# A change to a kernel

A Trainium2 kernel in raw Bass. Each change is traced through the code before it is run; then its result is given, and at the end why.

## The inputs

From the reference program:

~~~python
kernel_name = 'mk_xattn_ffn_d4_seqx_r8_9ecff3'
~~~

The reference program's inputs, by name, type and shape:

~~~text
x: float32 [16, 64, 128]
ctx_1024: float32 [16, 64, 128]
fside_1x16xSxS2_0: float32 [1, 16, 64, 64]
mask_BxS2_if0: int32 [16, 64]
mask_Bx1xSxS2_ik1: int32 [16, 1, 64, 64]
L0_xattn_Wq: float32 [128, 128]
L0_xattn_bq: float32 [128]
L0_xattn_Wk: float32 [128, 128]
L0_xattn_bk: float32 [128]
L0_xattn_Wv: float32 [128, 128]
L0_xattn_bv: float32 [128]
L0_xattn_Wo: float32 [128, 128]
L0_xattn_bo: float32 [128]
L0_ffn_gate_w: float32 [128, 8]
L0_ffn_gate_b: float32 [8]
L0_ffn_rw1: float32 [8, 128, 256]
L0_ffn_rb1: float32 [8, 256]
L0_ffn_rw2: float32 [8, 128, 256]
L0_ffn_rb2: float32 [8, 256]
L0_ffn_rw3: float32 [8, 256, 128]
L0_ffn_rb3: float32 [8, 128]
L0_ffn_sw1: float32 [2, 128, 256]
L0_ffn_sb1: float32 [2, 256]
L0_ffn_sw2: float32 [2, 128, 256]
L0_ffn_sb2: float32 [2, 256]
L0_ffn_sw3: float32 [2, 256, 128]
L0_ffn_sb3: float32 [2, 128]
L1_xattn_wqg: float32 [128]
L1_xattn_bqg: float32 [128]
L1_xattn_wkg: float32 [128]
L1_xattn_bkg: float32 [128]
L1_xattn_wvg: float32 [128]
L1_xattn_bvg: float32 [128]
L1_xattn_wql: float32 [128]
L1_xattn_bql: float32 [128]
L1_xattn_wkl: float32 [128]
L1_xattn_bkl: float32 [128]
L1_xattn_wvl: float32 [128]
L1_xattn_bvl: float32 [128]
L1_xattn_wp: float32 [128]
L1_xattn_bp: float32 [128]
L1_ffn_weight_q: int8 [128, 128]
L1_ffn_weight_scale: float32 [128]
L1_ffn_bias: float32 [128]
L2_xattn_Wk: float32 [128, 128]
L2_xattn_bk: float32 [128]
L2_xattn_Wv: float32 [128, 128]
L2_xattn_bv: float32 [128]
L2_xattn_Wq: float32 [128, 128]
L2_xattn_bq: float32 [128]
L2_xattn_Woff: float32 [80, 128]
L2_xattn_boff: float32 [80]
L2_xattn_Wo: float32 [128, 128]
L2_xattn_bo: float32 [128]
L2_ffn_scores: float32 [512, 8]
L2_ffn_expert_weights: float32 [512, 2]
L2_ffn_expert_indices: int32 [512, 2]
L2_ffn_w1: float32 [8, 128, 512]
L2_ffn_w2: float32 [8, 512, 128]
L2_ffn_bias: float32 [128]
L3_xattn_W_q: float32 [128, 128]
L3_xattn_b_q: float32 [128]
L3_xattn_W_k: float32 [128, 128]
L3_xattn_b_k: float32 [128]
L3_xattn_W_v: float32 [128, 128]
L3_xattn_b_v: float32 [128]
L3_xattn_W_o: float32 [128, 128]
L3_xattn_b_o: float32 [128]
L3_ffn_w_gate: float32 [384, 128]
L3_ffn_w_up: float32 [384, 128]
L3_ffn_w_down: float32 [128, 384]
~~~

## The kernel

This version passes the check below. Parts that the changes do not touch are left out, as marked.

~~~python
from contextlib import ExitStack
import numpy as np
import concourse.bass as bass
from concourse import mybir
P = 128
B, S, D = 16, 64, 128
T = B * S
NT = T // P
H, HD = 16, 8
NK = 5
NE, NSH, TOPK, FH = 8, 2, 2, 256
T2 = 512
# ... lines 13 to 80 left out
def build(nc, A, out):
    ctx = ExitStack()
    with ctx:
# ... lines 84 to 102 left out
        v4 = sb("v4", [P, B * 8 * 32])
# ... lines 104 to 114 left out
        dve_chain, pool_chain = sem("dve_chain"), sem("pool_chain")
# ... lines 116 to 132 left out
        x_done = sem("x_done")
# ... lines 134 to 167 left out
        cleared = sem("cleared")
# ... lines 169 to 174 left out
        def stay_busy(pe, count, bank):
            for _ in range(count):
                PE.matmul(ps[:, bank, 0:256], ident, const[:, 0:256], start=True, stop=True)
        n_sub, n_fm = [0], [0]
        stat_ready, std_ready, tr_ready = sem("var"), sem("std"), sem("hT")
        shift_ready, h_first, h_rest = sem("shift"), sem("h_first"), sem("h_rest")
# ... lines 181 to 184 left out
        def layernorm(feature_major=True, between=None):
            n = n_sub[0]
            n_sub[0] += 1
            nf = n_fm[0]
            @block.vector
            def _(dve):
# ... lines 191 to 204 left out
                for j in range(ON_DVE):
                    ins = V.tensor_scalar(h_tm[:, j, :], x_tm[:, j, :], mv[:, j, 0:1], rstd[:, j:j + 1],
                                          ALU.subtract, ALU.mult)
                    if j == 3:
                        ins.then_inc(h_first, 1)
                ins.then_inc(h_rest, 1)
            @block.scalar
            def _(act):
# ... lines 213 to 221 left out
                ins.then_inc(h_rest, 1)
# ... lines 223 to 229 left out
            if feature_major:
                @block.tensor
                def _(pe):
                    if n == 0:
                        pe.wait_ge(const_in, 16)
                    for k in range(2):
                        if k == 0:
                            pe.wait_ge(h_first, n + 1)
                        else:
                            pe.wait_ge(h_rest, 2 * n + 2)
# ... lines 240 to 247 left out
        def wait_h_tm(eng):
            eng.wait_ge(h_first, n_sub[0])
            eng.wait_ge(h_rest, 2 * n_sub[0])
# ... lines 251 to 355 left out
        def attention(n, layer, wq, wo, bo, prepared, masked, bm_ready=None):
# ... lines 357 to 373 left out
            if masked:
                @block.tensor
                def _(pe):
                    pe.wait_ge(x_done, n)
# ... lines 378 to 492 left out
            def _(dve):
# ... lines 494 to 553 left out
                V.sem_inc(x_done, 1)
# ... lines 555 to 631 left out
        def moe0(n):
# ... lines 633 to 744 left out
            def _(dve):
# ... lines 746 to 792 left out
                V.sem_inc(x_done, 1)
# ... lines 794 to 841 left out
        def _(pool):
            pool.wait_ge(rest_in, REST)
            G.tensor_copy(picks_b[:].rearrange("p a b -> p (a b)"), l2buf[:, 0:26 * P]).then_inc(picks_ok, 1)
            pool.wait_ge(x_done, 1)
# ... lines 846 to 900 left out
        def channel_attention(n):
# ... lines 902 to 911 left out
            def _(pe):
# ... lines 913 to 922 left out
                stay_busy(pe, 5, 7)
            layernorm(feature_major=False)
            @block.tensor
            def _(pe):
# ... lines 927 to 936 left out
                for i in range(2):
                    pe.wait_ge(e_ok, i + 1)
                    stay_busy(pe, 3, 5)
                pe.wait_ge(turned, 1)
                stay_busy(pe, 4, 5)
# ... lines 942 to 954 left out
            def _(dve):
# ... lines 956 to 980 left out
                    all_stats(range(4 * k, 4 * k + 4))
                V.sem_inc(x_done, 1)
            @block.scalar
            def _(act):
                for b in range(2):
                    act.wait_ge(bias_ps, b + 1)
                    AC.activation(qb[:, NT * b:NT * b + NT].rearrange("p m s e -> p (m s e)"), ps[:, 2 + b, :], ACT.Copy)\
                        .then_inc(bias_sb, 1)
                for i in range(2):
                    act.wait_ge(sub_ok, i + 1)
                    AC.activation(at[:, i], at[:, i], ACT.Exp, scale=float(D) ** -0.5).then_inc(e_ok, 1)
                keys_values_l2_blocks(act, (0, 1), 6)
        channel_attention(2)
        wq8b = sb("wq8b", [P, P], BF16)
        ident_b = sb("ident_b", [P, P], BF16)
        l3_keys = (sem("L3_k_ps"), sem("L3_k_sb"))
        def int8_linear(n):
            s = lambda name: sem(f"int8_{name}")
            xq_ok, xT_ps, xT_ok, y_ps = s("x"), s("xT_ps"), s("xT"), s("y")
            am = arena[:, 0:8]
            xs = arena[:, 8:16]
            inv = arena[:, 16:24]
            t = arena[:, 1024:2048].rearrange("p (j c) -> p j c", j=NT)
            y = arena[:, 2048:3072].rearrange("p (j c) -> p j c", j=NT)
            xq = arena[:, 3072:3584].bitcast(BF16).rearrange("p (j c) -> p j c", j=NT)
            xT = arena[:, 3584:4096].bitcast(BF16)
            weight_banks = ((6, 0, 4), (7, 4, 8), (5, 8, 9))
            layernorm(feature_major=False)
            norm = n_sub[0]
            @block.vector
            def _(dve):
                dve.wait_ge(rest_in, REST)
                V.tensor_copy(wq8b[:], wq8[:])
                V.tensor_copy(ident_b[:], ident)
                wait_h_tm(dve)
                dve_link(V.tensor_reduce(am, h_tm[:], AX.X, ALU.max, apply_absolute_value=True))
                dve_link(V.tensor_scalar(xs, am, 1e-6, 1.0 / 127.0, ALU.max, ALU.mult))
                dve_link(V.reciprocal(inv, xs))
                dve_link(V.tensor_tensor(t, h_tm[:], over(inv, 2, D), ALU.mult))
                dve_link(V.tensor_scalar(t, t, MAGIC, -MAGIC, ALU.add, ALU.add))
                V.tensor_scalar(xq, t, -128.0, 127.0, ALU.max, ALU.min).then_inc(xq_ok, 1)
                dve_link(V.tensor_tensor(x_tm[:], x_tm[:], over(row("L1_ffn_bias"), 1, NT), ALU.add))
                for k in range(2):
                    r = slice(4 * k, 4 * k + 4)
                    dve.wait_ge(y_ps, k + 1)
                    dve_link(V.tensor_tensor(y[:, r], ps[:, 2 + k, :].rearrange("p (j c) -> p j c", j=4),
                                             over(xs[:, r], 2, D), ALU.mult))
                    dve_link(V.tensor_tensor(y[:, r], y[:, r], over(row("L1_ffn_weight_scale"), 1, 4), ALU.mult))
                    dve_link(V.tensor_tensor(x_tm[:, r], x_tm[:, r], y[:, r], ALU.add))
                    all_stats(range(4 * k, 4 * k + 4))
                V.sem_inc(x_done, 1)
            @block.tensor
            def _(pe):
                tp = ps[:, 4, :].bitcast(BF16)
                pe.wait_ge(chan_added, 2)
                keys_values_l2(pe, (2, 3), 0)
                pe.wait_ge(chan_added, 4)
                stay_busy(pe, 2, 5)
                pe.wait_ge(std_ready, norm)
                stay_busy(pe, 4, 5)
                pe.wait_ge(h_first, norm)
                stay_busy(pe, 7, 5)
                pe.wait_ge(xq_ok, 1)
                for j in range(NT):
                    ins = PE.transpose(tp[:, P * j:P * j + P], xq[:, j], ident_b[:])
                ins.then_inc(xT_ps, 1)
                pe.wait_ge(xT_ok, 1)
                for k in range(2):
                    for j in range(4):
                        i = 4 * k + j
                        ins = PE.matmul(ps[:, 2 + k, P * j:P * j + P], xT[:, P * i:P * i + P], wq8b[:],
                                        start=True, stop=True)
                    ins.then_inc(y_ps, 1)
                pe.wait_ge(wq_ok, 1)
                for k, (bank, c0, c1) in enumerate(weight_banks):
                    for c in range(c0, c1):
                        ins = PE.transpose(ps[:, bank, P * (c - c0):P * (c - c0) + P], wn[:, c, :], ident)
                    ins.then_inc(wT_ps, 1)
                pe.wait_ge(kv_ok, 8)
# ... lines 1060 to 1068 stand in the diff
                act.wait_ge(xT_ps, 1)
                AC.activation(xT, ps[:, 4, :].bitcast(BF16), ACT.Copy).then_inc(xT_ok, 1)
                for k, (bank, c0, c1) in enumerate(weight_banks):
                    act.wait_ge(wT_ps, k + 1)
                    AC.activation(wT[:, c0:c1, :].rearrange("p c k -> p (c k)"), ps[:, bank, 0:P * (c1 - c0)], ACT.Copy)\
                        .then_inc(wT_ok, 1)
        int8_linear(3)
        def deformable(n):
            s = lambda name: sem(f"def_{name}")
            q_ps, q_sb, qt_ps, qt_ok, qx_ok = s("q_ps"), s("q_sb"), s("qt_ps"), s("qt"), s("qx")
            off_ps, parts_ok, parts1_ok, mv_ps, ix_ok = s("off_ps"), s("parts0"), s("parts1"), s("moved_ps"), s("ix")
            bc_ps, half_ok, ramp_ok, near_ok = s("bc_ps"), s("half"), s("ramp"), s("near")
            smp_ps, smp_ok, turned = s("sampled_ps"), s("sampled"), s("turned")
            cx_ok = s("ctx_sb")
            v_ok, prod_ok, sc_ok, e_ok, p_ok, c_ok, cT_ps, cT_ok, y_ps = (
                s("sv"), s("prod"), s("scores"), s("exp"), s("weights"), s("ctx"), s("ctxT_ps"), s("ctxT"), s("y"))
            off_sb, edge_ps, edge_ok = s("off_sb"), s("edge_ps"), s("edge")
            kvc = kexp[:].rearrange("p (j h m) -> p j h m", j=NT, h=H)
            hats = arena[:].rearrange("p (i r c) -> p i r c", i=2, r=20)
            qt = v4[:, 64:1088].rearrange("p (i h b d) -> p i h b d", i=4, h=H, b=2)
            cxn = v4[:, 1088:2112].rearrange("p (i g c) -> p i g c", i=4, g=4)
            cx = l2buf[:, 2560:3584].rearrange("p (i b c) -> p i b c", i=4, b=2)
            smp = l2buf[:, 2560:3840].rearrange("p (i k c) -> p i k c", i=2, k=NK)
            prod = v4[:, 2112:2752].rearrange("p (i r c) -> p i r c", i=2, c=16)
            sc = v4[:, 2752:2752 + 320].rearrange("p (i r b) -> p i r b", i=2, b=2)
            mx = v4[:, 3072:3104]
            rs = v4[:, 3104:3136]
            warm = v4[:, 0:1]
            edge = h_tm[:].rearrange("p j d -> p (j d)")[:, 0:640].rearrange("p (g i c) -> p g i c", g=4, i=4)
            spread_rows = const[:, C_SPREAD:C_SPREAD + 16 * NK]
            spare = ctx_tm[:].rearrange("p j d -> p (j d)")
            off = [l2buf[:, 5632:6144], spare[:, 0:512]]
            t1 = [l2buf[:, 6144:6656], spare[:, 512:1024]]
            parts = [v.bitcast(BF16).rearrange("p (i c) -> p i c", i=3) for v in (l2buf[:, 3840:4608], v4[:, 3136:3904])]
            ixm = l2buf[:, 4608:5632].bitcast(BF16).rearrange("p (g c) -> p g c", g=4)
            qx = l2buf[:, 0:2560].rearrange("p (i r c) -> p i r c", i=2, c=16)
            sv = l2buf[:, 5632:8192].rearrange("p (i r c) -> p i r c", i=2, c=16)
            turned_ps = ps[:, 6:8, :].rearrange("p k c -> p (k c)")[:, 0:NK * P]
            turned_rows = turned_ps.rearrange("p (r c) -> p r c", c=32)
            units = [(hg, half) for hg in range(4) for half in range(2)]
            one = const[:, C_IOTA + 1:C_IOTA + 2]
            qscale = 1.0 / float(np.sqrt(HD))
            def is_act(c):
                return c in ACT_BLOCKS
            def on_act(m):
                return len(ACT_BLOCKS) * (m // 10) + sum(c <= m % 10 for c in ACT_BLOCKS)
            def on_dve(m):
                return m + 1 - on_act(m)
            layernorm()
            @block.tensor
            def _(pe):
                for k in range(2):
                    wait_h_fm(pe, k)
                    PE.matmul(ps[:, 6 + k, :], mat("L2_xattn_Wq"), h_fm[:, 512 * k:512 * k + 512],
                              start=True, stop=True).then_inc(q_ps, 1)
                pe.wait_ge(q_sb, 2)
                qv = q_fm[:].rearrange("p (j b q) -> p j b q", j=NT, b=2)
                for g in range(2):
                    for b in range(2):
                        ins = PE.matmul(ps[S * b:S * b + S, 2 + g, :], woff[:, g, :], qv[:, :, b, :], start=True, stop=True)
                    ins.then_inc(off_ps, 1)
                pe.wait_ge(l3_keys[1], 2)
                for j in range(NT):
                    for b in range(2):
                        c = (j // 2) * 256 + P * b
                        ins = PE.matmul(ps[S * (j % 2):S * (j % 2) + S, c // 512, c % 512:c % 512 + P],
                                        h_fm[:, P * j + S * b:P * j + S * b + S], mat("L2_xattn_Wq"), start=True, stop=True)
                ins.then_inc(qt_ps, 1)
            MOVES = ((0, slice(0, 256)), (0, slice(256, 512)), (1, slice(0, 512)), (2, slice(0, 512)), (3, slice(0, 512)))
            MOVE_STEPS = (None, 0, 1, 5, 7)
            def move(pe, k):
                hg, c = MOVES[k]
                if k == 3:
                    pe.wait_ge(edge_ok, 1)
                if k >= 1:
                    pe.wait_ge(ix_ok, k)
                    pe.wait_ge(parts1_ok, 1 if hg < 2 else 2)
                for i in range(3):
# ... lines 1147 to 1206 left out
                link(E.tensor_tensor(t, o, parts[g][:, 0, c], ALU.subtract))
                E.tensor_scalar(o, o, S - 0.5, S + 0.5, ALU.max, ALU.min)
                link(E.tensor_copy(parts[g][:, 1, c], t))
                E.tensor_tensor(parts[g][:, 2, c], t, parts[g][:, 1, c], ALU.subtract).then_inc(done, 1)
            NW = 2 * len(units)
            def chunks(w):
                return list(range(5 * (w % 2), 5 * (w % 2) + 5)) if w // 2 + 1 < len(units) else []
            def hat_rows(u, c):
                return hats[:, u % 2, 2 * c:2 * c + 2, :].rearrange("p r c -> p (r c)")
            def weigh(eng, E, link, hg):
                eng.wait_ge(p_ok, hg + 1)
                eng.wait_ge(v_ok, 4 * hg + 4)
                values = sv[:, hg % 2].rearrange("p r (b d) -> p (r b) d", b=2)
                link(E.tensor_tensor(values, values, over(sc[:, hg % 2].rearrange("p r b -> p (r b)"), 2, HD), ALU.mult))
                by_k = sv[:, hg % 2].rearrange("p (i k h) c -> p i k (h c)", i=4, k=NK)
                link(E.tensor_tensor(by_k[:, :, 0:2], by_k[:, :, 0:2], by_k[:, :, 2:4], ALU.add))
                link(E.tensor_tensor(by_k[:, :, 0], by_k[:, :, 0], by_k[:, :, 1], ALU.add))
                E.tensor_tensor(cxn[:, :, hg], by_k[:, :, 0], by_k[:, :, 4], ALU.add).then_inc(c_ok, 1)
            @block.gpsimd
            def _(pool):
                positions(pool, G, pool_link, 0, slice(4, 8), parts1_ok)
                positions(pool, G, pool_link, 1, slice(0, 8), parts1_ok)
                for hg in range(3):
                    weigh(pool, G, pool_link, hg)
            @block.vector
            def _(dve):
                positions(dve, V, dve_link, 0, slice(0, 4), parts_ok)
                dve.wait_ge(qt_ps, 1)
                for c in range(4):
                    src = ps[:, c // 2, 256 * (c % 2):256 * (c % 2) + 256].rearrange("p (b h d) -> p h b d", b=2, h=H)
                    bias = over(row("L2_xattn_bq").rearrange("p (h d) -> p h d", h=H), 2, 2)
                    ins = V.tensor_tensor(qt[:, c], src, bias, ALU.add)
                ins.then_inc(qt_ok, 1)
            @block.tensor
            def _(pe):
                def broadcast(u, c):
                    hg, half = units[u]
                    m = 10 * u + c
                    if m >= 3:
                        if is_act((m - 3) % 10):
                            pe.wait_ge(half_ok, on_act(m - 3))
                        else:
                            pe.wait_ge(near_ok, on_dve(m - 3))
                    for i in range(2):
                        ins = PE.matmul(ps[:, m % 3, 256 * i:256 * i + 256], picks_b[:, 2 * c + i, :],
                                        ixm[:, hg, 256 * half:256 * half + 256], start=True, stop=True)
                    ins.then_inc(bc_ps, 1)
                def sample(w):
                    u, i = w // 2, w % 2
                    hg, half = units[u]
                    pe.wait_ge(near_ok, on_dve(10 * u + 9))
                    pe.wait_ge(ramp_ok, on_act(10 * u + 9))
                    if w >= 1:
                        pe.wait_ge(smp_ok, w)
                    for par in range(2):
                        j = 4 * half + 2 * i + par
                        for hl in range(4):
                            ins = PE.matmul(ps[32 * hl:32 * hl + 32, 4 + par, 0:NK * S], kvc[:, j, 4 * hg + hl, :],
                                            hats[:, u % 2, NK * hl:NK * hl + NK, S * (2 * i + par):S * (2 * i + par) + S],
                                            start=True, stop=True)
                    ins.then_inc(smp_ps, 1)
                def turn(w):
                    pe.wait_ge(smp_ok, w + 1)
                    if w >= 1:
                        pe.wait_ge(prod_ok, w)
                        pe.wait_ge(v_ok, w)
                    for k in range(NK):
                        ins = PE.transpose(turned_ps[:, P * k:P * k + P], smp[:, w % 2, k, :], ident)
                    ins.then_inc(turned, 1)
                pe.wait_ge(off_sb, 2)
                pe.wait_ge(parts_ok, 1)
                move(pe, 0)
                pe.wait_ge(qt_ok, 1)
                pe.wait_ge(ix_ok, 1)
                for c in range(10):
                    broadcast(0, c)
                pe.wait_ge(kv_ok, 8)
                for w in range(NW + 2):
                    if w in MOVE_STEPS[1:]:
# ... lines 1286 to 1291 stand in the diff
                        broadcast(w // 2 + 1, c)
                    if w >= 2:
# ... lines 1294 to 1300 stand in the diff
                    for b in range(2):
                        ins = PE.transpose(ps[:, jp // 2, 256 * (jp % 2) + P * b:256 * (jp % 2) + P * b + P],
                                           cx[:, jp, b, :], ident)
                    if jp % 2 == 1:
                        ins.then_inc(cT_ps, 1)
                for k in range(2):
                    pe.wait_ge(cT_ok, k + 1)
                    for i in range(4):
                        j = 4 * k + i
                        ins = PE.matmul(ps[:, 2 + k, P * i:P * i + P], o_fm[:, P * j:P * j + P], mat("L2_xattn_Wo"),
                                        start=True, stop=True)
                    ins.then_inc(y_ps, 1)
            @block.scalar
            def _(act):
                def spread_q(hg):
                    act.wait_ge(qt_ok, 1)
                    if hg >= 2:
                        act.wait_ge(prod_ok, 4 * (hg - 1))
                    src = over(qt[:, :, 4 * hg:4 * hg + 4].rearrange("p i h b d -> p i (h b d)"), 2, NK)
                    dst = qx[:, hg % 2].rearrange("p (i k h) c -> p i k (h c)", i=4, k=NK)
                    AC.activation(dst, src, ACT.Copy, scale=qscale).then_inc(qx_ok, 1)
                def ramp(u, c):
                    m = 10 * u + c
                    act.wait_ge(bc_ps, m + 1)
                    if u >= 2:
                        act.wait_ge(smp_ps, 2 * (u - 1))
                    AC.activation(hat_rows(u, c), ps[:, m % 3, :], ACT.Relu).then_inc(half_ok, 1)
                def other_side(u, c):
                    m = 10 * u + c
                    act.wait_ge(half_ok, on_act(m))
                    AC.activation(hat_rows(u, c), hat_rows(u, c), ACT.Relu, bias=one, scale=-1.0).then_inc(ramp_ok, 1)
                def exponentials(hg):
                    act.wait_ge(sc_ok, hg + 1)
                    AC.activation(sc[:, hg % 2], sc[:, hg % 2], ACT.Exp).then_inc(e_ok, 1)
                def to_sbuf(w):
                    act.wait_ge(smp_ps, w + 1)
                    if w >= 2:
                        act.wait_ge(turned, w - 1)
                    AC.activation(smp[:, w % 2].rearrange("p k (b q) -> p b k q", b=2),
                                  ps[:, 4:6, 0:NK * S].rearrange("p b (k q) -> p b k q", k=NK), ACT.Copy).then_inc(smp_ok, 1)
                def keep_values(w):
                    hg, jp = w // 4, w % 4
                    act.wait_ge(turned, w + 1)
                    act.wait_ge(prod_ok, w + 1)
                    if jp == 0 and hg >= 2:
                        act.wait_ge(c_ok, hg - 1)
                    AC.activation(sv[:, hg % 2, 20 * jp:20 * jp + 20], turned_rows[:, :, 16:32], ACT.Copy).then_inc(v_ok, 1)
                keep_positions(act, 0)
                for c in ACT_BLOCKS:
# ... lines 1350 to 1359 stand in the diff
                        to_sbuf(w - 1)
                    mine = [c for c in chunks(w) if is_act(c)]
                    for c in mine:
                        ramp(w // 2 + 1, c)
                    if w >= 2:
                        keep_values(w - 2)
                    for c in mine:
                        other_side(w // 2 + 1, c)
                    if w % 4 == 2 and w // 4 + 1 < 4:
                        spread_q(w // 4 + 1)
                    if w % 4 == 2 and w >= 6:
                        exponentials(w // 4 - 1)
                exponentials(3)
                act.wait_ge(c_ok, 4)
                for b in range(2):
                    src = cxn[:].rearrange("p i g (h b d) -> p i (g h) b d", h=4, b=2)[:, :, :, b, :]
                    ins = AC.activation(cx[:, :, b, :].rearrange("p i (h d) -> p i h d", h=H), src, ACT.Copy)
                ins.then_inc(cx_ok, 1)
                for k in range(2):
                    act.wait_ge(cT_ps, k + 1)
                    dst = o_fm[:, 512 * k:512 * k + 512].rearrange("p (i t b q) -> p i t b q", i=2, t=2, b=2)
                    src = ps[:, k, :].rearrange("p (i b t q) -> p i t b q", i=2, b=2, t=2)
                    for i in range(2):
                        ins = AC.activation(dst[:, i], src[:, i], ACT.Copy)
                    ins.then_inc(cT_ok, 1)
            @block.vector
            def _(dve):
                def near(u, c):
                    m = 10 * u + c
                    dve.wait_ge(bc_ps, m + 1)
                    if u >= 2:
                        dve.wait_ge(smp_ps, 2 * (u - 1))
                    V.tensor_scalar(hat_rows(u, c), ps[:, m % 3, :], 0.0, 1.0, ALU.max, ALU.min).then_inc(near_ok, 1)
                def hat(u, c):
                    if not is_act(c):
                        near(u, c)
                def multiply(w):
                    hg, jp = w // 4, w % 4
                    dve.wait_ge(turned, w + 1)
                    if jp == 0:
                        dve.wait_ge(qx_ok, hg + 1)
                    V.tensor_tensor(prod[:, w % 2], turned_rows[:, :, 0:16], qx[:, hg % 2, 20 * jp:20 * jp + 20],
                                    ALU.mult).then_inc(prod_ok, 1)
                def add_up(w):
                    hg, jp, pr = w // 4, w % 4, prod[:, w % 2]
                    dve.wait_ge(prod_ok, w + 1)
                    if jp == 0 and hg >= 2:
                        dve.wait_ge(c_ok, hg - 1)
                    dve_link(V.tensor_reduce(sc[:, hg % 2, 20 * jp:20 * jp + 20, :],
                                             pr.rearrange("p r (b d) -> p r b d", b=2), AX.X, ALU.add))
                def by_point(hg):
                    v = sc[:, hg % 2].rearrange("p (i k h) b -> p i (h b) k", i=4, k=NK)
                    return v, lambda t: t.rearrange("p (i c) -> p i c", i=4)
                def keep_inside(hg):
                    v = sc[:, hg % 2].rearrange("p r b -> p (r b)")
                    dve_link(V.tensor_tensor(v, v, edge[:, hg].rearrange("p i c -> p (i c)"), ALU.mult))
                def softmax(hg):
                    v, ic = by_point(hg)
                    dve.wait_ge(edge_ok, hg // 2 + 1)
                    keep_inside(hg)
                    dve_link(V.tensor_reduce(ic(mx), v, AX.X, ALU.max))
                    V.tensor_tensor(v, v, over(ic(mx), 3, NK), ALU.subtract).then_inc(sc_ok, 1)
                def normalise(hg):
                    v, ic = by_point(hg)
                    dve.wait_ge(e_ok, hg + 1)
                    dve_link(V.tensor_reduce(ic(rs), v, AX.X, ALU.add))
                    V.reciprocal(rs, rs)
                    keep_inside(hg)
                    V.tensor_tensor(v, v, over(ic(rs), 3, NK), ALU.mult).then_inc(p_ok, 1)
                for c in range(10):
                    hat(0, c)
                for w in range(NW + 2):
                    for c in chunks(w)[:2]:
                        hat(w // 2 + 1, c)
                    if w >= 2:
                        multiply(w - 2)
                    for c in chunks(w)[2:4]:
                        hat(w // 2 + 1, c)
# ... lines 1438 to 1455 left out
                V.sem_inc(x_done, 1)
# ... lines 1457 to 1467 left out
        def moe2(n, beside_experts, beside_gelu):
            s = lambda name: sem(f"moe2_{name}")
            up_ps, g_ok, y_ps, y_added, gates_ok = s("up_ps"), s("gelu"), s("y"), s("y_added"), s("gates")
            hid = arena[:, 0:4096].rearrange("p (i k t) -> p i k t", i=2, k=4)
            idf = arena[:, 4096:4104].rearrange("p (j k) -> p j k", j=4)
            g2 = arena[:, 4128:4192].rearrange("p (j k e) -> p j k e", j=4, k=2)
            gates = arena[:, 4192:4224].rearrange("p (j e) -> p j e", j=4)
            layernorm()
            @block.vector
            def _(dve):
                beside_experts(dve, -1)
                dve.wait_ge(moe2_in, 64)
                dve_link(V.tensor_copy(idf, idx[:]))
                for k in range(TOPK):
                    eq = over(idf[:, :, k], 2, NE)
                    ins = V.tensor_tensor(g2[:, :, k, :], eq, over(const[:, C_IOTA:C_IOTA + NE], 1, 4), ALU.is_equal)
                dve_link(ins)
                for k in range(TOPK):
                    ins = V.tensor_tensor(g2[:, :, k, :], g2[:, :, k, :], over(gw[:, :, k], 2, NE), ALU.mult)
                dve_link(ins)
                dve_link(V.tensor_tensor(gates, g2[:, :, 0, :], g2[:, :, 1, :], ALU.add))
                wait_h_tm(dve)
                dve_link(V.tensor_tensor(x_tm[:], x_tm[:], over(row("L2_ffn_bias"), 1, NT), ALU.add))
                for j in range(4, NT):
                    tile_stats(j)
                for e in range(NE):
                    dve.wait_ge(y_ps, e + 1)
                    if e >= 1:
                        dve.wait_ge(y_added, e)
                    for j in range(4):
                        ins = V.scalar_tensor_tensor(out=x_tm[:, j], in0=ps[:, 4 + e % 2, P * j:P * j + P],
                                                     scalar=gates[:, j, e:e + 1], in1=x_tm[:, j],
                                                     op0=ALU.mult, op1=ALU.add)
                    ins.then_inc(y_added, 1)
                    beside_experts(dve, e)
                dve.wait_ge(y_added, NE)
                for j in range(4):
                    ins = tile_stats(j)
                dve_link(ins)
                V.sem_inc(x_done, 1)
            @block.tensor
            def _(pe):
                wait_h_fm(pe)
                pe.wait_ge(moe2_in, 64)
                def up(e):
                    for k in range(4):
                        if e >= 1:
                            pe.wait_ge(g_ok, 4 * (e - 1) + k + 1)
                        elif k >= 2:
                            pe.wait_ge(l3_v_sb, 4 if k == 2 else 3)
                        PE.matmul(ps[:, k, :], m2w1[:, e, P * k:P * k + P], h_fm[:, 0:T2], start=True, stop=True)\
                            .then_inc(up_ps, 1)
                def down(e):
                    pe.wait_ge(g_ok, 4 * e + 4)
                    if e >= 2:
                        pe.wait_ge(y_added, e - 1)
                    for j in range(4):
                        for k in range(4):
                            ins = PE.matmul(ps[:, 4 + e % 2, P * j:P * j + P], hid[:, e % 2, k, P * j:P * j + P],
                                            m2w2[:, e, k, :], start=(k == 0), stop=(k == 3))
                    ins.then_inc(y_ps, 1)
                up(0)
                for e in range(NE):
                    if e + 1 < NE:
                        up(e + 1)
                    down(e)
            @block.scalar
            def _(act):
                for e in range(NE):
                    if e >= 2:
                        act.wait_ge(y_ps, e - 1)
                    for k in range(4):
                        act.wait_ge(up_ps, 4 * e + k + 1)
                        AC.activation(hid[:, e % 2, k, :], ps[:, k, :], ACT.Gelu).then_inc(g_ok, 1)
                    beside_gelu(act, e)
        @block.sync
        def _(sp):
            sp.wait_ge(x_done, 4)
            sp.dma_start(m2w1, A["moe2_w1"]).then_inc(moe2_in, 16)
            sp.dma_start(m2w2, A["moe2_w2"]).then_inc(moe2_in, 16)
            sp.dma_start(idx[:], A["moe2_idx"]).then_inc(moe2_in, 16)
# ... lines 1549 to 1555 stand in the diff
            sp.wait_ge(x_done, 5)
            sp.wait_ge(moe2_in, 64)
            sp.dma_start(masks, A["attn_mask"].rearrange("(j p) k -> p j k", p=P)).then_inc(moe2_in, 16)
            for b in range(2):
                sp.dma_start(bias[S * b:S * b + S].rearrange("p (h k) -> p h k", h=H),
                             A["attn_bias"].rearrange("h q k -> q h k")).then_inc(moe2_in, 16)
        def free_after_5(eng):
            eng.wait_ge(x_done, 5)
        l3, (evacuate, guard_keys, expand_keys, guard_values, spread_values, l3_v_sb) = keys_values(
            6, "L3", "L3_xattn_W_k", "L3_xattn_W_v", "L3_xattn_b_q", "L3_xattn_b_k", "L3_xattn_b_v",
            True, l2buf[:, 0:5120], (6, 7, 3, 2), free_after_5, keys=l3_keys)
        seen_order = (7, 6, 5, 4, 3, 2, 1, 0)
        most = arena[:, 7680:8192].rearrange("p (j k) -> p j k", j=NT)
        def beside_experts(dve, e):
            if e < 0:
                for g in range(4):
                    evacuate(dve, g)
            elif e == 0:
                guard_keys(dve)
            elif e == 1:
                expand_keys(dve)
            elif e in (2, 3):
                guard_values(dve, e - 2)
            if e == 3:
                tmp = arena[:, 6144:7168]
                dve.wait_ge(moe2_in, BIAS_IN)
                V.tensor_scalar(tmp, bias, 0.0, 1e4, ALU.max, ALU.min)
                V.tensor_scalar(seen, masks, 0, None, ALU.not_equal)
                dve_link(V.tensor_scalar(bias, bias, 0.0, -1e4, ALU.min, ALU.max))
                V.tensor_scalar(most, seen, 2e4, -1e4, ALU.mult, ALU.add)
                V.tensor_scalar(seen_scale, seen, SCALE, None, ALU.mult)
                dve_link(V.tensor_tensor(bias, bias, tmp, ALU.add))
            if e in (4, 5, 6):
                if e == 6:
                    dve.wait_ge(l3[1], 4)
                for j in seen_order[3 * (e - 4):3 * (e - 3)]:
                    V.tensor_tensor(seen_bias[:, j], bias.rearrange("p (h k) -> p h k", h=H),
                                    over(most[:, j], 1, H), ALU.min).then_inc(bm_ready, 1)
        def beside_gelu(act, e):
            if e >= 5:
                spread_values(act, {5: (0, 1), 6: (2,), 7: (3,)}[e])
        moe2(5, beside_experts, beside_gelu)
        layernorm()
        attention(6, "L3", "L3_xattn_W_q", "L3_xattn_W_o", "L3_xattn_b_o", l3, True, bm_ready)
        def ffn3(n):
            s = lambda name: sem(f"ffn3_{name}")
            col_ok, all_ps, scale_ok = s("max_cols"), s("max_all"), s("scale")
            x_ok, mm_ps, mm_sb, g_ok, sig_ok, st_ok, up_ok, gt_ok, o_ok, y_ps = (
                s("x"), s("products"), s("products_sb"), s("gate"), s("sigmoid"), s("sigmoid_t"), s("up"),
                s("rounded"), s("out"), s("y"))
            NCH = I3 // P
            chunk = lambda v, c: v[:, 1024 * c:1024 * c + 1024]
            up = arena[:, 0:3072]
            gate = arena[:, 3072:6144]
            sig = arena[:, 6144:9216]
            cm = arena[:, 9324:9340]
            top = arena[:, 9342:9343]
            amax = arena[:, 9343:9344]
            scl = arena[:, 9344:9350]
            inv = arena[:, 9350:9356]
            real = arena[:, 9356:9362]
            magic, minus_magic = arena[:, 9364:9365], arena[:, 9365:9366]
            X, GT, UP, GS, OUT = range(5)
            def tokens(v, start, n):
                return v.rearrange("p (c t) -> p c t", c=NCH)[:, :, start:start + n]
            @block.tensor
            def _(pe):
                pe.wait_ge(x_done, n)
                stay_busy(pe, 3, 0)
            layernorm()
            def all_max(dve, i):
                dve.wait_ge(all_ps, i + 1)
                dve_link(V.tensor_reduce(top, ps[:, 7, 0:P], AX.X, ALU.max))
                dve_link(V.tensor_scalar(scl[:, i:i + 1], top, real[:, i:i + 1], 1e-12, ALU.mult, ALU.max))
                dve_link(V.reciprocal(inv[:, i:i + 1], scl[:, i:i + 1]))
                V.scalar_tensor_tensor(out=inv[:, i:i + 1], in0=inv[:, i:i + 1], scalar=32767.0, in1=real[:, i:i + 1],
                                       op0=ALU.mult, op1=ALU.mult).then_inc(scale_ok, 1)
                dve.wait_ge(scale_ok, i + 1)
            @block.tensor
            def _(pe):
                def maximum(m):
                    pe.wait_ge(col_ok, m + 1)
                    PE.matmul(ps[:, 7, 0:P], amax.broadcast_to([P, P]), ident, start=True, stop=True).then_inc(all_ps, 1)
                maximum(X)
                pe.wait_ge(wT_ok, 3)
                stay_busy(pe, 3, 0)
                for i, c0 in ((0, 0), (1, 3)):
                    for c in range(NCH):
                        for k in range(2):
                            m = 6 * i + 2 * c + k
                            if m < 2:
                                pe.wait_ge(x_ok, k + 1)
                            if m >= 4:
                                pe.wait_ge(mm_sb, m - 3)
                            PE.matmul(ps[:, m % 4, :], wT[:, c0 + c, :], h_fm[:, 512 * k:512 * k + 512],
                                      start=True, stop=True).then_inc(mm_ps, 1)
# ... lines 1652 to 1658 stand in the diff
                    for j in range(4 * k, 4 * k + 4):
                        if j % 2 == 0:
                            pe.wait_ge(o_ok, min(j // 2 + 1, 3))
                        for c in range(NCH):
                            ins = PE.matmul(ps[:, k, P * (j % 4):P * (j % 4) + P],
                                            up[:, 1024 * c + P * j:1024 * c + P * j + P], wT[:, 6 + c, :],
                                            start=(c == 0), stop=(c == NCH - 1))
                    ins.then_inc(y_ps, 1)
            @block.scalar
            def _(act):
                def evacuate(i):
                    for m in range(6 * i, 6 * i + 6):
                        act.wait_ge(mm_ps, m + 1)
                        AC.activation((gate, up)[i][:, 512 * (m % 6):512 * (m % 6) + 512], ps[:, m % 4, :], ACT.Copy)\
                            .then_inc(mm_sb, 1)
                evacuate(0)
                evacuate(1)
                for c in range(NCH):
                    act.wait_ge(g_ok, c + 1)
                    AC.activation(chunk(sig, c), chunk(gate, c), ACT.Sigmoid, scale=scl[:, GT:GT + 1]).then_inc(sig_ok, 1)
                    act.wait_ge(sig_ok, c + 1)
                    AC.activation(chunk(sig, c), chunk(sig, c), ACT.Identity, bias=magic, scale=65536.0).then_inc(st_ok, 1)
                act.wait_ge(scale_ok, UP + 1)
                for c in range(NCH):
                    AC.activation(chunk(up, c), chunk(up, c), ACT.Identity, bias=magic, scale=inv[:, UP:UP + 1])\
                        .then_inc(up_ok, 1)
                for c in range(NCH):
                    act.wait_ge(up_ok, c + 1)
                    AC.activation(chunk(up, c), chunk(up, c), ACT.Identity, bias=minus_magic).then_inc(gt_ok, 1)
                act.wait_ge(scale_ok, GS + 1)
                for c in range(NCH):
                    AC.activation(chunk(gate, c), chunk(gate, c), ACT.Identity, bias=magic, scale=inv[:, GS:GS + 1])\
                        .then_inc(gt_ok, 1)
                act.wait_ge(scale_ok, OUT + 1)
                AC.activation(tokens(up, 512, 512), tokens(up, 512, 512), ACT.Identity, bias=magic, scale=inv[:, OUT:OUT + 1]).then_inc(gt_ok, 1)
            @block.vector
            def _(dve):
                V.memset(magic, MAGIC)
                V.memset(minus_magic, -MAGIC)
                V.memset(real[:, X:X + 1], 1.0 / 32767.0)
                wait_h_tm(dve)
                V.tensor_reduce(amax, h_tm[:].rearrange("p j d -> p (j d)"), AX.X, ALU.max, apply_absolute_value=True)\
                    .then_inc(col_ok, 1)
                all_max(dve, X)
                wait_h_fm(dve)
                marks = []
                for k in range(2):
                    v = h_fm[:, 512 * k:512 * k + 512]
                    marks.append(dve_mark(V.tensor_scalar(v, v, inv[:, X:X + 1], MAGIC, ALU.mult, ALU.add)))
                for k in range(2):
                    v = h_fm[:, 512 * k:512 * k + 512]
                    dve.wait_ge(dve_chain, marks[k])
                    V.tensor_scalar(v, v, -MAGIC, None, ALU.add).then_inc(x_ok, 1)
                for i in (GT, UP):
                    ins = V.tensor_scalar(real[:, i:i + 1], scl[:, X:X + 1], 1.0 / 32767.0, None, ALU.mult)
                dve_link(ins)
                def maxima(i):
                    for c in range(6):
                        dve.wait_ge(mm_sb, 6 * i + c + 1)
                        ins = V.tensor_reduce(cm[:, c:c + 1], (gate, up)[i][:, 512 * c:512 * c + 512], AX.X, ALU.max,
                                              apply_absolute_value=True)
                    dve_link(ins)
                    V.tensor_reduce(amax, cm[:, 0:6], AX.X, ALU.max).then_inc(col_ok, 1)
                maxima(0)
                all_max(dve, GT)
                mark = dve_mark(V.tensor_scalar(chunk(gate, 0), chunk(gate, 0), inv[:, GT:GT + 1], MAGIC, ALU.mult, ALU.add))
                for c in range(NCH):
                    after = mark
                    if c + 1 < NCH:
                        mark = dve_mark(V.tensor_scalar(chunk(gate, c + 1), chunk(gate, c + 1), inv[:, GT:GT + 1], MAGIC,
                                                        ALU.mult, ALU.add))
                    dve.wait_ge(dve_chain, after)
                    V.tensor_scalar(chunk(gate, c), chunk(gate, c), -MAGIC, None, ALU.add).then_inc(g_ok, 1)
                V.tensor_scalar(real[:, GS:GS + 1], scl[:, GT:GT + 1], 1.0 / 65536.0 / 32767.0, None, ALU.mult)
                maxima(1)
                for c in range(NCH):
                    dve.wait_ge(st_ok, c + 1)
                    dve_link(V.tensor_scalar(chunk(sig, c), chunk(sig, c), -MAGIC, 65535.0, ALU.add, ALU.min))
# ... lines 1737 to 1826 left out
~~~

## The check

Each version is built for the chip and then run in the instruction-level simulator with its race detector on. The run must end, and the outputs must be finite and agree with the reference within bounds. A version can fail by a data race, a semaphore race, a deadlock, NaN or inf, wrong values, a read of memory that it has not written, or a refusal by the build. The simulator fills memory that was never written with NaN and refuses most reads of bytes that still belong to an earlier tile.

## Change 1, to the kernel above

~~~diff
--- before.py
+++ after.py
@@ -1060,9 +1060,9 @@
                 for k in range(2):
                     PE.matmul(ps[:, k, :], mat("L3_xattn_W_k"), ctx_fm[:, 512 * k:512 * k + 512],
                               start=True, stop=True).then_inc(l3_keys[0], 1)
-                stay_busy(pe, 4, 4)
+                stay_busy(pe, 8, 4)
                 pe.wait_ge(stat_ready, norm + 1)
-                stay_busy(pe, 2, 4)
+                stay_busy(pe, 3, 4)
             @block.scalar
             def _(act):
                 keys_values_l2_blocks(act, (2, 3), 0)
@@ -1286,6 +1286,8 @@
                         move(pe, MOVE_STEPS.index(w))
                     if w in EDGE_STEPS:
                         turn_edge(pe, EDGE_STEPS.index(w))
+                    if w == 0:
+                        sample(0)
                     if w in (0, 2, 6, 10):
                         pe.wait_ge(ix_ok, {0: 2, 2: 3, 6: 4, 10: 5}[w])
                     for c in chunks(w)[:3]:
@@ -1294,7 +1296,7 @@
                         turn(w - 2)
                     for c in chunks(w)[3:]:
                         broadcast(w // 2 + 1, c)
-                    if w < NW:
+                    if 0 < w < NW:
                         sample(w)
                 pe.wait_ge(cx_ok, 1)
                 for jp in range(4):
@@ -1350,10 +1352,11 @@
                     ramp(0, c)
                 for c in ACT_BLOCKS:
                     other_side(0, c)
-                spread_q(0)
                 for w in range(NW + 2):
                     if w in MOVE_STEPS[1:]:
                         keep_positions(act, MOVE_STEPS.index(w))
+                    if w == 0:
+                        spread_q(0)
                     if w in EDGE_STEPS:
                         keep_edge(act, EDGE_STEPS.index(w))
                     if 1 <= w <= NW:
@@ -1549,7 +1552,7 @@
             sp.dma_start(gw[:], A["moe2_gw"]).then_inc(moe2_in, 16)
         @block.gpsimd
         def _(pool):
-            pool.wait_ge(x_done, 5)
+            wait_h_tm(pool)
             G.memset(v4[:], 0.0).then_inc(cleared, 1)
         @block.sync
         def _(sp):
@@ -1652,7 +1655,7 @@
                     maximum(GT + i)
                 maximum(GS)
                 pe.wait_ge(gt_ok, 2 * NCH)
-                stay_busy(pe, 7, 5)
+                stay_busy(pe, 10, 5)
                 maximum(OUT)
                 stay_busy(pe, 2, 5)
                 for k in range(2):
~~~

### Trace

1. The hunks in order.
 - int8 tail on PE: two `stay_busy` counts into bank 4 rise (4 to 8, 2 to 3).
 - deformable PE loop: `sample(0)` moves ahead of the `ix_ok` wait and of `chunks(0)`. It touches banks 4 and 5, `hats[:, 0]`, `kvc` and `smp_ps`.
 - `if w < NW` becomes `if 0 < w < NW`.
 - ScalarE: `spread_q(0)` moves from before the loop to after `keep_positions(act, 1)` at w=0. It touches `qx[:, 0]`, `qt` and `qx_ok`.
 - Pool: the wait before `G.memset(v4[:], 0.0)` changes from `x_done >= 5` to `wait_h_tm(pool)`, that is `h_first` and `h_rest`.
 - ffn3 PE: `stay_busy(pe, 7, 5)` becomes 10, on bank 5.

2. int8 dummy matmuls. Can they meet a reader of bank 4? ScalarE reads bank 4 in `AC.activation(xT, ps[:, 4, :].bitcast(BF16), ...).then_inc(xT_ok, 1)`, and PE has already passed `pe.wait_ge(xT_ok, 1)` before the y matmuls. The counts only lengthen a run that already wrote bank 4, columns 0:256, from `ident` and `const`. A later PE write to bank 4 follows in PE order; the Trainium skill's TensorE page says matmuls start and complete in program order. `stay_busy` has no increment, so no semaphore count moves.

3. `sample(0)` on PE, w=0: u=0, i=0, hg=0, half=0. Its waits are `near_ok >= on_dve(9)` and `ramp_ok >= on_act(9)`, which together count all ten blocks of unit 0. ScalarE produces its share in `ramp(0, c)` and `other_side(0, c)`, both before its loop. VectorE produces its share in `for c in range(10): hat(0, c)`, also before its loop. Neither needs anything PE issues after `sample(0)`, as the ten `broadcast(0, c)` already stand ahead. `kvc` is covered by `pe.wait_ge(kv_ok, 8)` just before the loop. There is no cycle here.

4. Is the `ix_ok >= 2` wait, now after `sample(0)`, needed to protect banks 4 and 5? That depends on the bank `move` and `turn_edge` write, which lies in the omitted lines. Printed banks in this phase are 0 to 2 for `broadcast`, 4 and 5 for samples, and 6 and 7 for turned rows, so bank 3 is free for it. No finding rests on this. `sample(0)` reads `hats`, not `ixm`, so its operands do not need `ix_ok`.

5. Does the first increment of `smp_ps` still mean the same thing? At w=0 `sample(0)` runs once, and w=1..15 run at the old place, giving 16 increments in the same order. `to_sbuf(0)` at w=1 waits for `smp_ps >= 1`. Unit 2 hats wait for `smp_ps >= 2`, meaning samples 0 and 1 have read `hats[:, 0]`. The moved call strengthens nothing and drops nothing.

6. `spread_q(0)` on ScalarE at w=0. `MOVE_STEPS[1:]` is (0, 1, 5, 7), so `keep_positions(act, 1)` now comes first. It needs PE's `move(1)`, issued at the start of PE's w=0 trip behind `ix_ok >= 1` and `parts1_ok >= 1`. Pool's `positions(...)` gives `parts1_ok` without any use of `qx_ok`. The first reader of `qx` is `multiply(0)` at w=2, with `dve.wait_ge(qx_ok, 1)`. PE reaches `turn(0)` without `qx_ok` as well. Values and count stay as they were: one increment for hg=0, the next at w=2 for hg=1.

7. Pool memset. What number does `wait_h_tm(pool)` wait for? It expands to `eng.wait_ge(h_first, n_sub[0])` and `eng.wait_ge(h_rest, 2 * n_sub[0])`, with `n_sub[0]` read when the body is traced. Bodies must be traced at once. If they were traced later, `wait_h_tm(dve)` in `int8_linear` would demand the last sublayer's count before int8 could feed the later ones, and the passing kernel would hang. This block stands after `deformable`'s code and before the line `moe2(5, beside_experts, beside_gelu)`. `moe2` itself calls `layernorm()`, which raises `n_sub[0]`, so that increase has not happened yet.

8. So the value counts normalizations up to and including the one opening `deformable`. With one per sublayer it is `h_first >= 5`, `h_rest >= 10`. Both are reached at the start of deformable attention, long before `V.sem_inc(x_done, 1)` makes `x_done` equal 5. The removed wait was the one covering the whole of that sublayer.

9. Does Pool's own order close the gap? Its preceding work is `for hg in range(3): weigh(pool, G, pool_link, hg)`, for hg = 0, 1, 2. The last `weigh` needs `p_ok >= 3` and `v_ok >= 12`. Once it passes, the memset is free to start. What still uses `v4` then?
 - `prod = v4[:, 2112:2752]`: VectorE writes it in `multiply(w)` up to w=15 and reads it in `add_up`. `v_ok >= 12` covers only `prod_ok` 12, that is w up to 11; 12 to 15 remain unordered with the memset.
 - `sc[:, 1]` in `v4[:, 2912:3072]`: used for hg=3 by `add_up`, `softmax`, ScalarE `exponentials(3)` and `normalise`.
 - `mx` and `rs` at 3072:3136: VectorE, hg=3.
 - `cxn = v4[:, 1088:2112]`: ScalarE reads all of it after `act.wait_ge(c_ok, 4)`. Pool supplies three of the four; the fourth must come from elsewhere.

10. Could a hidden line order these? `v4` is `[P, 4096]` and the memset covers all of it. ScalarE's read of `cxn` waits only for `c_ok >= 4`, while the memset increments `cleared` instead. Pool would need a wait after ScalarE's `cx_ok`; the printed Pool body has none after its third `weigh`. Lines 1457 to 1467 are not shown, but the old code carried its own `x_done` wait at this point. The architecture page of the Trainium skill describes engines as running in parallel, synchronizing only through semaphores, so nothing else supplies the order.

11. Effect on values: `cxn` groups 0 to 2 may be zeroed before ScalarE copies them into `cx`, spoiling the output. The race detector would see the unordered pair before any comparison.

12. ffn3 hunk. `stay_busy(pe, 10, 5)` writes bank 5 from `const`. Apart from `stay_busy` and its `layernorm()`, the printed ffn3 code uses banks 0 to 3 and 7, and the old run of seven already wrote bank 5 at this place. It adds time only.

13. Weighing. The re-ordered `sample(0)` and `spread_q(0)` appear sound, with only the unseen bank of `move` open. The memset of `v4` has lost its only guard against VectorE's and ScalarE's last head group, and that lack of order holds on every schedule. The forecast is a data race on `v4`, between the Pool memset and `prod`/`sc`/`cxn` accesses.

Verdict before the run: it fails with a data race (chance of passing: 5 in 100).

### Result

The version failed with a data race.

~~~text
RaceCondition: Single-core race (core 0)
WRITE(v4) without proper synchronization with prior op READ(v4) which is DVE instruction #500, but this WRITE is only synchronized with DVE instructions through #498.
Prior Instruction I-3654 : DVE TensorReduce wait:S[def_prod]>=15 out=[dt.float32@v4_set+2992:[[4096, 128], [1, 40]]] in=[dt.float32@v4_set+2112:[[4096, 128], [8, 40], [1, 8]]] op=AluOpType.add axis=AxisListType.X  update:S[dve_chain]++1
Current Instruction I-3711 :  PL Memset wait:S[h_rest]>=10 out=[dt.float32@v4_set:[[4096, 128], [1, 4096]]] mode=Const constant=0  update:S[cleared]++1
~~~

## Trying a fix

Steps 8 to 10 found it. I-3654 is `add_up(14)`: `def_prod>=15`, reading `prod` at 2112, writing `sc[:, 1]` at 2992. I-3711 is Pool's memset behind `h_rest>=10`, ordered after DVE #498, not #500. It needs the sublayer's end, `x_done >= 5`.

~~~diff
--- before.py
+++ after.py
@@ -1553,5 +1553,5 @@
         @block.gpsimd
         def _(pool):
-            wait_h_tm(pool)
+            pool.wait_ge(x_done, 5)
             G.memset(v4[:], 0.0).then_inc(cleared, 1)
         @block.sync
~~~

VectorE raises `x_done` to 5 only after the last head group, so the memset again follows the uses of `prod`, `sc` and `cxn`. The wait and increment stood in the passing kernel, so they add no cycle. The moved `sample(0)` and `spread_q(0)` and the longer dummy runs remain. The main risk is a second fault there, likely only if the left-out `move` writes bank 4 or 5. Chance of passing: 91 in 100.

The patched version passed the check.

The pass confirms that `x_done >= 5` orders the memset after the `v4` uses; the patched version was not run on a chip. Lines 1438 to 1455, just before `V.sem_inc(x_done, 1)`, are left out, so that this increment follows ScalarE's read of `cxn` rests on the pass and not on printed code. It cures the fault by restoring the old line, and gives up the earlier start of the clear. A wait on `cx_ok` after Pool's third `weigh` is another place, but left-out lines may use `v4` later. The moved `sample(0)` and `spread_q(0)` ran only together with the rest.

## Why change 1 failed

A clear of a whole buffer has to wait for something that follows the last use of every slice by every engine. The rule comes from the message and from the Trainium skill's overview: engines run in parallel and synchronize only through semaphores. Before the change, VectorE's end-of-sublayer increment of `x_done` gave that order. A chip is exposed too, since zeros can land in live scores or context (not run).

The trace in hindsight. The forecast before the run was right. Steps 7 to 9 decided it: the build-time value of `n_sub[0]`, the count 10, and the hg=3 uses of `v4` that Pool's three `weigh` calls do not cover. The message confirms 10.

Step 9 is likely too wide in "12 to 15 remain unordered with the memset". It follows `v_ok` alone, but `weigh` also waits for `p_ok`, and the message orders the memset after DVE through #498, with `add_up(14)` at #500. Uses of w=12 and 13 are thus likely ordered; the lines that place `add_up` and `normalise` are left out. Step 4 left the bank of `move` open, also on left-out lines; the patched version keeps `sample(0)` there and passed, which settles that doubt for the simulator only.

To carry over. When a wait before a whole-buffer clear is replaced by a counter taken from a build-time variable, compute its value at that line and check that it, together with the clearing engine's other waits and any explicit drain, comes after the last read and the last write of every slice, including work that other engines do for the last group.
